# A change to a kernel

A Trainium2 kernel in raw Bass. Each change is traced through the code before it is run; then its result is given, and at the end why.

## The inputs

From the reference program:

~~~python
kernel_name = 'mk_adj_resnorm_d2_adj_256_531f40'
~~~

The reference program's inputs, by name, type and shape:

~~~text
x: float32 [8, 2048, 256]
adj: int32 [8, 2048, 2048]
L0_gnn_W: float32 [512, 256]
L0_gnn_b: float32 [256]
L1_gnn_W: float32 [256, 256]
L1_gnn_a1: float32 [32]
L1_gnn_a2: float32 [32]
L1_gnn_edge_emb: float32 [50, 8]
L1_gnn_ln_gamma: float32 [256]
L1_gnn_ln_beta: float32 [256]
~~~

## The kernel

This version passes the check below. Parts that the changes do not touch are left out, as marked.

~~~python
import numpy as np
import concourse.bass as bass
from concourse import mybir
from contextlib import ExitStack
F32 = mybir.dt.float32
BF16 = mybir.dt.bfloat16
I32 = mybir.dt.int32
ALU = mybir.AluOpType
ACT = mybir.ActivationFunctionType
AX = mybir.AxisListType.X
P = 128
B, N, C = 8, 2048, 256
H, DH = 8, 32
T = N // P
TOP = 25
PART = 13
LIST = 32
CH = N // 16
CAND = 16 * 8
ROW = C + H
MARK = 4096.0
FAR = -1.0e30
# ... lines 23 to 34 stand in the diff
    _at = RING_AT[-1] + SLOTS[len(RING_AT) - 1] if RING_AT else 0
    RING_AT.append(_at if _at + _k <= RING else 0)
RING_AT += [RING - SLOTS[-1] - SLOTS[-2], RING - SLOTS[-1]]
def _overlap(u, w):
    return RING_AT[u] < RING_AT[w] + SLOTS[w] and RING_AT[w] < RING_AT[u] + SLOTS[u]
BACK = [min(d for d in range(1, 5) if d == 4 or _overlap(u, (u - d) % T)) for u in range(T)]
SORT_AT = 12
LATE_AT = 4
def build(nc, x, adj, w0, b0, w1, a1, a2, emb, gamma, beta, out):
    ctx = ExitStack()
    with ctx:
# ... lines 46 to 51 left out
        def dram(name, width):
            return nc.dram_tensor(name, (B * N, width), F32).ap()
        agg_d = dram("agg_d", C)
        x1_d = dram("x1_d", C)
        table_d = dram("table_d", ROW)
        first_d = nc.dram_tensor("first_d", (N, ROW), F32).ap()
        att_d = dram("att_d", C)
# ... lines 59 to 61 left out
        adj_i = [sb(f"adj_i{q}", [P, N], I32) for q in range(2)]
        adj_h2 = sb("adj_h2", [P, 2 * N], BF16)
        adj_h = [adj_h2[:, N * q:N * (q + 1)] for q in range(2)]
# ... lines 65 to 72 left out
        wide = sb("wide", [P, T * ROW])
        moved = sb("moved", [P, T * LIST])
        fill = sb("fill", [P, T * LIST])
# ... lines 76 to 88 left out
        ring = sb("ring", [P, RING * ROW])
# ... lines 90 to 102 left out
        tab = [sb(f"tab{q}", [P, ROW]) for q in range(2)]
# ... lines 104 to 113 left out
        w1_s = sb("w1_s", [P, 2, ROW + H])
        b0_s = sb("b0_s", [1, C])
        b1_s = sb("b1_s", [1, ROW + H])
        a1_s = sb("a1_s", [P, DH])
        a2_s = sb("a2_s", [P, DH])
# ... lines 119 to 121 left out
        mark_h = sb("mark_h", [P, P], BF16)
        ones_h = sb("ones_h", [64, P], BF16)
        value_row = sb("value_row", [P, N])
        cols_h = sb("cols_h", [64, N], BF16)
# ... lines 126 to 140 left out
        cols_i = wide[:, N:2 * N].bitcast(I32)
        all_g = wide[:, 0:PART * C]
        mask = adj_i[1][:, :].bitcast(F32)
        heat = adj_h2[:, :].bitcast(F32)
        graph_tab = wide[:, :]
        heat_t = adj_i[0][:, :].bitcast(F32)
        score_p = [pb(f"score_p{h}", [P, N // 2]) for h in range(2)]
# ... lines 148 to 153 left out
        weights_ld = sem("weights_ld")
        consts_done = sem("consts_done")
        weights_done = sem("weights_done")
# ... lines 157 to 216 left out
        def need(eng, s, value):
            if not isinstance(value, int) or value > 0:
                eng.wait_ge(s, value)
        def hold(eng, s, value):
            if not isinstance(value, int):
                eng.wait_ge(s, value)
                eng.sem_inc(passed, 1)
            elif value > 0:
                eng.wait_ge(s, value)
        half, hl = T // 2, T // 2 * LIST
        def landed(eng, dma_sem, count, to):
            eng.wait_ge(dma_sem, count)
            eng.sem_clear(dma_sem)
            eng.sem_inc(to, 1)
        def tile_at(u, width):
            return ring[:, RING_AT[u] * ROW:RING_AT[u] * ROW + SLOTS[u] * width]
        def gathered(order_b, u):
            return 16 * (order_b * sum(SLOTS[u % 4::4]) + sum(SLOTS[u % 4:u + 1:4]))
        def two_back(n, t):
            return n - 1 if t else n
# ... lines 237 to 247 stand in the diff
            stage2(B - 1, True, True)
            stage2(B, False, True)
        block = ctx.enter_context(nc.Block())
        @block.sync
        def _(sp):
            sp.dma_start(w0_s[:, :, :], w0.rearrange("(c p) n -> p c n", p=P)).then_inc(weights_ld, 16)
            sp.dma_start(w1_s[:, :, 0:C], w1.rearrange("(c p) n -> p c n", p=P)).then_inc(weights_ld, 16)
            sp.dma_start(b0_s[:, :], b0.rearrange("(a n) -> a n", a=1)).then_inc(weights_ld, 16)
            sp.dma_start(a1_s[:, :], a1.rearrange("(a n) -> a n", a=1).broadcast_to([P, DH])).then_inc(weights_ld, 16)
            sp.dma_start(a2_s[:, :], a2.rearrange("(a n) -> a n", a=1).broadcast_to([P, DH])).then_inc(weights_ld, 16)
            sp.dma_start(gam[:, :], gamma.rearrange("(a n) -> a n", a=1).broadcast_to([P, C])).then_inc(weights_ld, 16)
            sp.dma_start(bet[:, :], beta.rearrange("(a n) -> a n", a=1).broadcast_to([P, C])).then_inc(weights_ld, 16)
            sp.wait_ge(consts_done, 1)
            sp.dma_start(b1_s[:, ROW:ROW + H], emb[1:2, :]).then_inc(weights_ld, 16)
            def load_adj(b, t):
                n, q = b * T + t, t % 2
                need(sp, cast_done, n - 1)
                sp.dma_start(adj_i[q][:, :], adj_rows[tile_rows(b, t), :]).then_inc(adj_ld[q], 16)
            def search_again(b):
                hold(sp, flag_ready, 2 * b + 1)
                over = sp.value_load(flag_i[0:1, bass.ds(2 * b, 1)])
                with sp.If(over > 0):
                    with sp.Fori(0, T) as t:
                        sp.wait_ge(again_used, b * T + t)
                        sp.dma_start(adj_i[0][:, :], adj_rows[bass.ds(b * N + t * P, P), :])\
# ... lines 273 to 277 left out
            def load_pair(b, t):
                n, q = b * T + t, t % 2
                if t == 0:
                    hold(sp, graph_out, b + 1)
                need(sp, x1_ready, two_back(n, t))
                sp.dma_start(pair[q][:, 0:C], x_rows[tile_rows(b, t), :]).then_inc(pair_ld[q], 16)
                sp.dma_start(pair[q][:, C:2 * C], agg_d[tile_rows(b, t), :]).then_inc(pair_ld[q], 16)
            def store_table(b, t):
                n, q = b * T + t, t % 2
                sp.wait_ge(tab_ready, n + 1)
                sp.dma_start(x1_d[tile_rows(b, t), :], x1[q][:, :]).then_inc(tab_out[q], 16)
                sp.dma_start(table_d[tile_rows(b, t), :], tab[q][:, :]).then_inc(tab_out[q], 16)
                if t == T - 1:
# ... lines 291 to 301 stand in the diff
                        if not t_f:
                            load_pair(b - 1, 0)
                        if t_f < T - 1:
                            load_pair(b - 1, t_f + 1)
# ... lines 306 to 317 stand in the diff
                hold(sp, flag_ready, 2 * b + 2)
                many = sp.value_load(flag_i[0:1, bass.ds(2 * b + 1, 1)])
                with sp.If(many > 0):
                    sp.dma_start(graph_tab.rearrange("p (t c) -> p t c", c=ROW),
                                 table_d[bass.ds(b * N, N), :].rearrange("(t p) c -> p t c", p=P))\
                        .then_inc(dense_dma, 16)
                    landed(sp, dense_dma, 16, dense_tab)
                    with sp.Fori(0, T) as t:
                        sp.wait_ge(dense_mask, b * T + t)
                        sp.dma_start(adj_i[0][:, :], adj_rows[bass.ds(b * N + t * P, P), :])\
# ... lines 328 to 330 left out
                        sp.dma_start(att_d[bass.ds(b * N + t * P, P), :], all_res[:, :])\
# ... lines 332 to 337 left out
            def load_pair2(b, t):
# ... lines 339 to 342 left out
                sp.dma_start(pair[q][:, 0:C], att_d[tile_rows(b, t), :]).then_inc(pair_ld[q], 16)
# ... lines 344 to 348 left out
            def stage2(b, reduce, finish):
                t_f = 0
                for u in range(T):
                    for _ in range(FINISH[u] if finish else 0):
# ... lines 353 to 360 left out
                if finish:
                    store_final(b - 1, T - 1)
            program(sp, stage1, bridge, stage2)
            for q in range(2):
                sp.wait_ge(final_out[q], 16 * B * T // 2)
        @block.gpsimd
        def _(pool):
            steps = 0
            def step(last):
                nonlocal steps
                steps += 1
# ... lines 372 to 399 stand in the diff
            assert steps == CONSTS
            redone = pool.alloc_register("redone")
            pool.reg_mov(redone, 0)
            def gather(b, u, table, width, order_b):
                n, before = order_b * T + u, order_b * T + u - BACK[u] + 1
                if table is x_rows:
                    hold(pool, rows_used0, before)
                elif isinstance(order_b, int) and order_b == B and u < BACK[u]:
                    pool.wait_ge(rows_used0, before)
                else:
                    hold(pool, rows_used, before - B * T)
                for k in range(SLOTS[u]):
                    at = u * LIST + k
                    pool.indirect_dma_start(
                        out=tile_at(u, width)[:, k * width:(k + 1) * width], out_offset=None, in_=table,
                        in_offset=bass.IndirectOffsetOnAxis(ap=idx_cur[:, at:at + 1], axis=0),
                        bounds_check=B * N - 1, oob_is_err=False).then_inc(rows_ld[u % 4], 16)
            def scatter(order_b, u, to):
                n, q = order_b * T + u, u % 2
                hold(pool, res_ready, n + 1)
                pool.indirect_dma_start(
                    out=to, out_offset=bass.IndirectOffsetOnAxis(ap=own_cur[:, u:u + 1], axis=0),
                    in_=res[q][:, :], in_offset=None, bounds_check=B * N - 1,
                    oob_is_err=False).then_inc(res_out[q], 16)
            def redo(b):
                hold(pool, flag_ready, 2 * b + 2)
                many = pool.value_load(flag_i[0:1, bass.ds(2 * b + 1, 1)])
                with pool.If(many > 0):
                    for q in range(2):
                        hold(pool, res_out[q], 16 * half * (b + 1))
                    with pool.Fori(0, T) as u:
                        for part, slots in enumerate((range(PART), range(PART, TOP))):
                            hold(pool, redo_idx, 2 * (b * T + u) + part + 1)
                            for i, k in enumerate(slots):
                                pool.indirect_dma_start(
                                    out=all_g[:, i * C:(i + 1) * C], out_offset=None, in_=x_rows,
                                    in_offset=bass.IndirectOffsetOnAxis(ap=all_idx[:, k:k + 1], axis=0),
                                    bounds_check=B * N - 1, oob_is_err=False).then_inc(redo_dma, 16)
# ... lines 438 to 441 left out
                        pool.indirect_dma_start(
                            out=agg_d, out_offset=bass.IndirectOffsetOnAxis(ap=all_own[:, :], axis=0),
                            in_=all_res[:, :], in_offset=None, bounds_check=B * N - 1,
                            oob_is_err=False).then_inc(redo_dma, 16)
                        pool.reg_add(redone, redone, 16)
                        pool.wait_ge(redo_dma, redone)
                        pool.sem_inc(redo_out, 1)
                with pool.Else():
                    pool.sem_inc(redo_ld, 2 * T)
                    pool.sem_inc(redo_out, T)
            def end_graph(order_b):
# ... lines 453 to 459 stand in the diff
                    if u == T // 2:
# ... lines 461 to 475 stand in the diff
                for u in range(1, T):
# ... lines 477 to 483 stand in the diff
                        hold(pool, early_ready, B + b + 1)
                        pool.wait_ge(table_ready, B)
                    if u == T // 2:
# ... lines 487 to 497 stand in the diff
        @block.scalar
        def _(act):
            def cast(b, t):
                n, q = b * T + t, t % 2
                act.wait_ge(adj_ld[q], 16 * (b * (T // 2) + t // 2 + 1))
                need(act, score_ready, 2 * n - 2)
                act.activation(adj_h[q], adj_i[q][:, :], ACT.Copy,
                               accum_out=degree[:, bass.ds(n, 1)]).then_inc(cast_done, 1)
            def finish_a(b, t):
                n = b * T + t
# ... lines 508 to 510 left out
            def finish_b(b, t):
# ... lines 512 to 518 left out
                act.activation(tab[q][:, :], wh_p[:, 0:ROW], ACT.Copy)
                act.activation(self_s[:, bass.ds(n * H, H)], wh_p[:, ROW:ROW + H], ACT.Copy)\
                    .then_inc(tab_ready, 1)
                if t == T - 1:
                    act.wait_ge(summed, n + 1)
                    act.activation(mean_wh[:, bass.ds(b * C, C)], sum_p[:, 0:C], ACT.Copy,
                                   scale=1.0 / N).then_inc(mean_ready, 1)
            def finish(b, t):
                finish_a(b, t)
                if t:
                    finish_b(b, t - 1)
                act.wait_ge(var_ready, b * T + t + 1)
# ... lines 531 to 544 stand in the diff
                    for _ in range(FINISH[u]):
                        finish(B - 1, t_f)
                        t_f += 1
                    exps(0, u)
            def exps(b, u):
                n, w = b * T + u, SLOTS[u] * H
                act.wait_ge(logits_ready, n + 1)
                act.activation(pr[:, 0:w], e[:, 0:w], ACT.Exp).then_inc(exp_ready, 1)
            def elu(b, t):
                n = b * T + t
                act.wait_ge(norm_ready, n + 1)
                act.activation(neg[:, :], z[:, :], ACT.Relu, scale=-1.0)
                act.drain()
# ... lines 558 to 561 left out
            def dense(b):
# ... lines 563 to 565 left out
                with act.If(many > 0):
                    with act.Fori(0, T) as t:
                        with act.Fori(0, H) as h:
# ... lines 569 to 581 left out
            def stage2(b, reduce, finish):
                t_f = 0
                dense(b - 1)
                for u in range(T):
                    if FINISH[u] and not t_f:
                        root(b - 1, 0)
                    if reduce:
                        exps(b, u)
                    for _ in range(FINISH[u]):
                        elu(b - 1, t_f)
                        t_f += 1
                        root(b - 1, t_f)
# ... lines 594 to 602 stand in the diff
                for h in range(2):
                    need(pe, score_used, 2 * n + h - 1)
                    for c in range(2):
                        o = score_p[h][:, 512 * c:512 * (c + 1)]
                        at = slice(1024 * h + 512 * c, 1024 * h + 512 * (c + 1))
                        pe.matmul(o, mark_h[:, :], adj_h[q][:, at], start=True, stop=False)
                        last = pe.matmul(o, ones_h[:, :], cols_h[:, at], start=False, stop=True)
                    last.then_inc(score_ready, 1)
            def sum_flag(k, col):
                pe.wait_ge(flag_put, k)
# ... lines 613 to 630 left out
            def finish_b(b, t):
# ... lines 632 to 639 left out
                pe.matmul(wh_p[:, 0:ROW + H], ones[0:1, :], b1_s[0:1, :], start=True, stop=False)
                for c in range(2):
                    last = pe.matmul(wh_p[:, 0:ROW + H], x1_t[:, P * c:P * (c + 1)], w1_s[:, c, :],
# ... lines 643 to 649 left out
            def finish(b, t):
                finish_a(b, t)
                if t:
                    finish_b(b, t - 1)
                if t == T - 1:
                    finish_b(b, t)
            def attend(b, u):
                n, q = (B + b) * T + u, u % 2
                pe.wait_ge(rows_weighted, b * T + u + 1)
                need(pe, res_ready, n - 1)
                for k in range(SLOTS[u]):
# ... lines 661 to 677 stand in the diff
                    for _ in range(FINISH[u]):
                        finish(B - 1, t_f)
                        t_f += 1
                    attend(0, u)
            def dense(b):
                hold(pe, dense_out, T * b)
                pe.wait_ge(flag_ready, 2 * b + 2)
                many = pe.value_load(flag_i[0:1, bass.ds(2 * b + 1, 1)])
                with pe.If(many > 0):
                    hold(pe, dense_tab, b + 1)
                    with pe.Fori(0, T) as t:
                        for h in range(H):
                            m = (b * T + t) * H + h
                            pe.wait_ge(dense_e, m)
                            for c in range(T):
                                last = pe.matmul(
                                    score_p[c // 8][:, P * (c % 8):P * (c % 8 + 1)],
                                    graph_tab[:, c * ROW + C + h:c * ROW + C + h + 1].broadcast_to([P, P]),
# ... lines 696 to 706 left out
                            for c in range(T):
                                last = pe.matmul(sum_p[:, h * DH:(h + 1) * DH],
                                                 heat_t[:, P * c:P * (c + 1)],
                                                 graph_tab[:, c * ROW + h * DH:c * ROW + (h + 1) * DH],
# ... lines 711 to 714 left out
                    pe.sem_inc(dense_turn, 4 * T * H)
                    pe.sem_inc(dense_att, T * H)
            def stage2(b, reduce, finish_):
                dense(b - 1)
                for u in range(T if reduce else 0):
                    attend(b, u)
            program(pe, stage1, bridge, stage2)
        @block.vector
        def _(dve):
            v = nc.vector
# ... lines 725 to 743 stand in the diff
                    settle()
                    if r < 3:
                        v.match_replace(src, put(r), src, 0.0)
                        settle()
            def search(b, t):
                n = b * T + t
                settle()
                for h in range(2):
                    hold(dve, score_ready, 2 * n + h + 1)
                    for c in range(8):
                        at = 8 * (8 * h + c)
                        last = v.max(cand[:, at:at + 8], score_p[h][:, CH * c:CH * (c + 1)])
                    last.then_inc(score_used, 1)
                settle()
                v.tensor_reduce(eighth[:, t:t + 1],
                                cand[:, :].rearrange("p (c k) -> p c k", k=8)[:, :, 7], AX, ALU.max)
                settle()
                top_lists(cand[:, :], lambda r: lists[:, t * LIST + 8 * r:t * LIST + 8 * r + 8])
            def search_again(b):
                settle()
                v.tensor_reduce(flag_in[:, 1:2], eighth[:, :], AX, ALU.max)
                settle()
                v.tensor_scalar(flag_in[:, 0:1], flag_in[:, 1:2], MARK, None, ALU.is_gt)\
# ... lines 767 to 772 left out
                with dve.If(over > 0):
                    with dve.Fori(0, T) as t:
                        dve.wait_ge(again_ld, b * T + t + 1)
                        v.tensor_tensor(wide[:, 0:N], adj_i[0][:, :], value_row[:, :], ALU.mult)\
                            .then_inc(again_used, 1)
                        settle()
                        top_lists(wide[:, 0:N], lambda r: top[:, 8 * r:8 * r + 8])
# ... lines 780 to 784 left out
            def sort(b):
                at, cur = bass.ds(b * T, T), bass.ds(b * T * LIST, T * LIST)
                v.scalar_tensor_tensor(key[:, :], degree[:, at], float(T), rev[:, :],
                                       ALU.mult, ALU.add)
# ... lines 789 to 796 left out
                v.tensor_tensor(pick, order[:, :].unsqueeze(2).broadcast_to([P, T, T]),
                                key[:, :].unsqueeze(1).broadcast_to([P, T, T]), ALU.is_equal)
                settle()
                for i in range(2):
                    prod = wide[:, 0:hl * T].rearrange("p (u k t) -> p u k t", k=LIST, t=T)
                    v.tensor_tensor(prod, pick[:, half * i:half * (i + 1), :].unsqueeze(2)
                                    .broadcast_to([P, half, LIST, T]),
                                    lists[:, :].rearrange("p (t k) -> p k t", k=LIST).unsqueeze(1)
                                    .broadcast_to([P, half, LIST, T]), ALU.mult)
                    settle()
                    v.tensor_reduce(moved[:, hl * i:hl * (i + 1)],
                                    wide[:, 0:hl * T].rearrange("p (a t) -> p a t", t=T), AX, ALU.add)
                    settle()
                prod2 = small[:, :].rearrange("p (u t) -> p u t", t=T)
                v.tensor_tensor(prod2, pick, tno[:, :].unsqueeze(1).broadcast_to([P, T, T]), ALU.mult)
                settle()
                v.tensor_reduce(tile_of[:, :], prod2, AX, ALU.add)
                settle()
                first = moved[:, :].rearrange("p (u k) -> p u k", k=LIST)[:, :, 0:1]\
                    .broadcast_to([P, T, LIST])
                m3 = moved[:, :].rearrange("p (u k) -> p u k", k=LIST)
                v.scalar_tensor_tensor(fill[:, :].rearrange("p (u k) -> p u k", k=LIST), m3, MARK,
                                       first, ALU.is_le, ALU.mult)
                v.tensor_tensor(order[:, :], order[:, :], tile_of[:, :], ALU.add)
                v.tensor_scalar(own[:, :], tile_of[:, :], float(P), row_p[:, 0:1], ALU.mult, ALU.add)
                settle()
                v.scalar_tensor_tensor(moved[:, :], moved[:, :], MARK, moved[:, :],
                                       ALU.is_gt, ALU.mult)
                v.tensor_scalar(deg_all[:, at], order[:, :], float(T - 1), 1.0 / T,
                                ALU.subtract, ALU.mult)
                v.tensor_scalar(own_all[:, at], own[:, :], base_b[:, bass.ds(b, 1)], None, ALU.add)
                settle()
                v.tensor_tensor(moved[:, :], moved[:, :], fill[:, :], ALU.add)
                v.tensor_scalar(low_all[:, at], deg_all[:, at], float(TOP), LOWEST, ALU.is_gt, ALU.mult)
                v.tensor_scalar(has_all[:, at], deg_all[:, at], 0.5, None, ALU.is_gt)
                v.tensor_scalar(hasnt_all[:, at], deg_all[:, at], 0.5, None, ALU.is_lt)
                v.tensor_tensor(key[:, :], deg_all[:, at], slots_c[:, :], ALU.subtract)
                settle()
                v.tensor_scalar(moved[:, :], moved[:, :], -1.0, MARK + N, ALU.mult, ALU.add)
                v.tensor_reduce(key2[:, 0:1], key[:, :], AX, ALU.max)
                settle()
                v.tensor_scalar(idx_all[:, cur], moved[:, :], float(N - 1), base_b[:, bass.ds(b, 1)],
                                ALU.min, ALU.add)
# ... lines 840 to 859 left out
            def max_tile(b, u):
                n, q, k = b * T + u, u % 2, SLOTS[u]
                settle()
                wait_rows(b, u)
                v.tensor_reduce(y[:, :], tile_at(u, C).rearrange("p (k c) -> p c k", c=C),
                                AX, ALU.max).then_inc(rows_used0, 1)
                hold(dve, res_out[q], 16 * (b * half + u // 2))
                settle()
                v.tensor_scalar(res[q][:, :], y[:, :], low_all[:, bass.ds(n, 1)],
                                has_all[:, bass.ds(n, 1)], ALU.max, ALU.mult).then_inc(res_ready, 1)
            def variance(src, j, last=None):
# ... lines 871 to 874 left out
                return v.tensor_scalar(var[:, j:j + 1], mv[:, 2 * j + 1:2 * j + 2], EPS, None, ALU.add)
            def normal(dst, src, j):
                return v.tensor_scalar(dst, src, mv[:, 2 * j:2 * j + 1], rstd[:, j:j + 1],
                                       ALU.subtract, ALU.mult)
            def finish_a(b, t):
# ... lines 880 to 882 left out
                v.scalar_tensor_tensor(z[:, :], lin_p[:, 0:C], 0.0, pair[q][:, 0:C], ALU.max, ALU.add)
# ... lines 884 to 893 left out
            def redo(b):
# ... lines 895 to 898 left out
                with dve.If(many > 0):
                    with dve.Fori(0, T) as u:
# ... lines 901 to 904 left out
                        v.drain().then_inc(redo_idx, 1)
                        hold(dve, redo_ld, 2 * n + 1)
                        v.tensor_reduce(y[:, :], all_g.rearrange("p (k c) -> p c k", c=C),
                                        AX, ALU.max)
                        v.drain().then_inc(redo_idx, 1)
                        hold(dve, redo_ld, 2 * n + 2)
                        v.tensor_reduce(y2[:, :], all_g[:, 0:(TOP - PART) * C]
                                        .rearrange("p (k c) -> p c k", c=C), AX, ALU.max)
                        settle()
                        v.tensor_tensor(y[:, :], y[:, :], y2[:, :], ALU.max)
                        settle()
                        v.tensor_scalar(all_res[:, :], y[:, :], low_all[:, bass.ds(n, 1)],
                                        has_all[:, bass.ds(n, 1)], ALU.max, ALU.mult)
                        v.drain().then_inc(redo_res, 1)
                with dve.Else():
# ... lines 920 to 943 stand in the diff
                        if i:
                            finish_a(b - 1, t_f)
                        finish_b(b - 1, t_f)
# ... lines 947 to 952 stand in the diff
                pick = picks[:, bass.ds(b * T * T, T * T)].rearrange("p (u t) -> p u t", t=T)
                v.tensor_tensor(prod, pick.unsqueeze(2).broadcast_to([P, T, H, T]),
                                self_s[:, bass.ds(b * T * H, T * H)]
                                .rearrange("p (t h) -> p h t", h=H).unsqueeze(1)
                                .broadcast_to([P, T, H, T]), ALU.mult)
                v.tensor_tensor(far_cur[:, :].rearrange("p (u k) -> p u k", k=LIST),
                                kno[:, :].unsqueeze(1).broadcast_to([P, T, LIST]),
                                deg_all[:, bass.ds(b * T, T)].unsqueeze(2).broadcast_to([P, T, LIST]),
                                ALU.is_ge)
                settle()
                v.tensor_reduce(self_cur[:, :], wide[:, 0:T * H * T].rearrange("p (a t) -> p a t", t=T),
                                AX, ALU.add)
                v.tensor_scalar(far_cur[:, :], far_cur[:, :], FAR, None, ALU.mult)
                settle()
            def weights(b, u, fb, ft):
                q, k = u % 2, SLOTS[u]
                g3 = tile_at(u, ROW).rearrange("p (k c) -> p k c", c=ROW)
# ... lines 970 to 975 left out
                if b is not None:
                    wait_rows(B + b, u)
                    v.tensor_tensor(e3, g3[:, :, C:ROW], self_cur[:, u * H:(u + 1) * H].unsqueeze(1)
                                    .broadcast_to([P, k, H]), ALU.add)
# ... lines 980 to 982 left out
                if b is not None:
                    v.scalar_tensor_tensor(e[:, 0:k * H], e[:, 0:k * H], 0.2, e[:, 0:k * H],
                                           ALU.mult, ALU.max)
# ... lines 986 to 990 left out
                if b is not None:
                    v.tensor_tensor(e3, e3, far_cur[:, u * LIST:u * LIST + k].unsqueeze(2)
                                    .broadcast_to([P, k, H]), ALU.add)
                if item:
                    v.tensor_tensor(z[:, :], z[:, :], gam[:, :], ALU.mult)
                settle()
                if b is not None:
                    v.tensor_reduce(mx[:, :], e3.rearrange("p k h -> p h k"), AX, ALU.max)
                if item:
                    v.tensor_tensor(z[:, :], z[:, :], bet[:, :], ALU.add).then_inc(norm_ready, 1)
                if b is not None:
                    settle()
                    v.tensor_tensor(e3, e3, mx[:, :].unsqueeze(1).broadcast_to([P, k, H]),
                                    ALU.subtract).then_inc(logits_ready, 1)
            def combine(b, u):
# ... lines 1006 to 1008 left out
                v.scalar_tensor_tensor(res[q][:, :], mean_wh[:, bass.ds(b * C, C)],
                                       hasnt_all[:, bass.ds(n, 1)], att_p[q], ALU.mult, ALU.add)\
                    .then_inc(res_ready, 1)
            def attend(b, u, fb, ft):
                item = ft is not None
                if b is not None:
                    n, q, k = b * T + u, u % 2, SLOTS[u]
                    g3 = tile_at(u, ROW).rearrange("p (k c) -> p k c", c=ROW)
# ... lines 1017 to 1020 left out
                    v.tensor_reduce(su[:, :], p3.rearrange("p k h -> p h k"), AX, ALU.add)
# ... lines 1022 to 1024 left out
                if item:
                    hold(dve, elu_ready, fb * T + ft + 1)
                    v.scalar_tensor_tensor(y2[:, :], z[:, :], 0.0, neg[:, :], ALU.max, ALU.add)
                settle()
                if b is not None:
                    v.tensor_scalar(su[:, :], su[:, :], has_all[:, bass.ds(n, 1)], None, ALU.mult)
                if item:
                    v.scalar_tensor_tensor(y2[:, :], y2[:, :], -1.0, pair[ft % 2][:, C:2 * C],
                                           ALU.add, ALU.add).then_inc(pair_used, 1)
                settle()
                if b is not None:
                    v.tensor_tensor(p3, p3, su[:, :].unsqueeze(1).broadcast_to([P, k, H]), ALU.mult)
# ... lines 1037 to 1042 left out
                if b is not None:
                    g4 = g3[:, :, 0:C].rearrange("p k (h d) -> p k h d", d=DH)
                    v.tensor_tensor(g4, g4, p3.unsqueeze(3).broadcast_to([P, k, H, DH]), ALU.mult)\
                        .then_inc(rows_weighted, 1)
                if item:
# ... lines 1048 to 1050 left out
                    for j in range(0 if ft < T - 1 else 1, 2):
                        v.tensor_scalar(var[:, j:j + 1], mv[:, 2 * j + 1:2 * j + 2], EPS, None, ALU.add)
                    v.drain().then_inc(var_ready, 1)
# ... lines 1054 to 1062 left out
            def dense(b):
                hold(dve, dense_out, T * b)
                v.drain().then_inc(dense_go, 1)
                hold(dve, flag_ready, 2 * b + 2)
                many = dve.value_load(flag_i[0:1, bass.ds(2 * b + 1, 1)])
                with dve.If(many > 0):
                    with dve.Fori(0, T) as t:
# ... lines 1070 to 1072 left out
                        v.tensor_scalar(mask, adj_i[0][:, :], -FAR, FAR, ALU.mult, ALU.add)\
                            .then_inc(dense_mask, 1)
                        settle()
                        with dve.Fori(0, H) as h:
# ... lines 1077 to 1079 left out
                            for g in range(2):
                                v.tensor_scalar(heat[:, 1024 * g:1024 * (g + 1)], score_p[g][:, :],
                                                self_s[:, bass.ds(m, 1)], None, ALU.add)
                            settle()
                            v.scalar_tensor_tensor(heat, heat, 0.2, heat, ALU.mult, ALU.max)
                            settle()
                            v.tensor_tensor(heat, heat, mask, ALU.add)
                            settle()
                            v.tensor_reduce(peak[:, :], heat, AX, ALU.max)
                            settle()
                            v.tensor_scalar(peak[:, :], peak[:, :], -1.0, None, ALU.mult)
                            v.drain().then_inc(dense_e, 1)
# ... lines 1092 to 1097 left out
                        v.tensor_scalar(su[:, :], su[:, :], lone[:, 0:1], None, ALU.mult)
                        settle()
                        v.tensor_tensor(y[:, :].rearrange("p (h d) -> p h d", d=DH),
                                        sum_p[:, 0:C].rearrange("p (h d) -> p h d", d=DH),
                                        su[:, :].unsqueeze(2).broadcast_to([P, H, DH]), ALU.mult)
                        settle()
                        v.scalar_tensor_tensor(all_res[:, :], mean_wh[:, bass.ds(b * C, C)],
                                               lone[:, 1:2], y[:, :], ALU.mult, ALU.add)
                        v.drain().then_inc(dense_res, 1)
# ... lines 1107 to 1111 left out
            def bridge():
# ... lines 1113 to 1115 left out
                for u in range(T):
# ... lines 1117 to 1129 left out
                    if u == SORT_AT:
                        early_lists(1, B + 1)
            def stage2(b, reduce, finish):
                t_f = 0
                if reduce:
                    graph_terms(b)
                if isinstance(b, int) and b == B:
# ... lines 1137 to 1140 left out
                rb = b if reduce else None
                for u in range(T):
                    if reduce and u == LATE_AT:
                        late_lists(b, B + b)
                    if FINISH[u] and not t_f:
# ... lines 1146 to 1148 left out
                        v.drain().then_inc(var_ready, 1)
# ... lines 1150 to 1153 left out
                    for _ in range(1, FINISH[u]):
# ... lines 1155 to 1157 left out
                    if reduce and u == SORT_AT and not (isinstance(b, int) and b == B - 1):
                        early_lists(b + 1, B + b + 1)
                last_norm(b - 1)
            program(dve, stage1, bridge, stage2)
_INS = ["x", "adj", "L0_gnn_W", "L0_gnn_b", "L1_gnn_W", "L1_gnn_a1", "L1_gnn_a2",
        "L1_gnn_edge_emb", "L1_gnn_ln_gamma", "L1_gnn_ln_beta"]
def kernel(**inputs):
# ... lines 1165 to 1175 left out
    out = nc.dram_tensor("out_dram", (B, N, C), _mybir.dt.float32, kind="ExternalOutput").ap()
# ... lines 1177 to 1179 left out
~~~

## The check

Each version is built for the chip and then run in the instruction-level simulator with its race detector on. The run must end, and the outputs must be finite and agree with the reference within bounds. A version can fail by a data race, a semaphore race, a deadlock, NaN or inf, wrong values, a read of memory that it has not written, or a refusal by the build. The simulator fills memory that was never written with NaN and refuses most reads of bytes that still belong to an earlier tile.

## Change 1, to the kernel above

~~~diff
--- before.py
+++ after.py
@@ -23,12 +23,16 @@
 LOWEST = -3.0e38
 EPS = 1e-5
 SLOTS = [25, 19, 17, 15, 14, 13, 13, 12, 12, 11, 11, 10, 10, 9, 8, 8]
-SEARCH = [2, 2, 2, 2, 1, 1, 1, 1, 1, 1, 1, 1, 0, 0, 0, 0]
+SEARCH = [3, 2, 2, 1, 1, 1, 1, 1, 1, 1, 1, 1, 0, 0, 0, 0]
 FINISH = [0, 1, 1, 1, 1, 1, 1, 1, 1, 1, 1, 1, 1, 1, 1, 2]
-def ahead(u, lead):
-    done = min(sum(SEARCH[:u]) + lead, T) if u else 0
-    return range(done, min(sum(SEARCH[:u + 1]) + lead, T))
+def ahead(b, u, lead, search, more):
+    begun = 0 if isinstance(b, int) and b == -1 else lead
+    done = min(sum(SEARCH[:u]) + lead, T) if u else begun
+    here = range(done, min(sum(SEARCH[:u + 1]) + lead, T)) if search else []
+    then = range(lead) if more and u == SORT_AT + 1 else []
+    return [(b + 1, t) for t in here] + [(b + 2, t) for t in then]
 CONSTS = 22 + T
+SCORE_CONSTS = 8
 RING = sum(SLOTS[:3])
 RING_AT = []
 for _k in SLOTS[:-2]:
@@ -237,11 +241,12 @@
         def tile_rows(b, t):
             return bass.ds(b * N + t * P, P)
         def program(eng, stage1, bridge, stage2):
-            stage1(-1, True, False, False)
-            stage1(0, True, True, False)
-            with eng.Fori(1, B - 1) as b:
-                stage1(b, True, True, True)
-            stage1(B - 1, False, True, True)
+            stage1(-1, True, False, False, True)
+            stage1(0, True, True, False, True)
+            with eng.Fori(1, B - 2) as b:
+                stage1(b, True, True, True, True)
+            stage1(B - 2, True, True, True, False)
+            stage1(B - 1, False, True, True, False)
             bridge()
             with eng.Fori(1, B - 1) as b:
                 stage2(b, True, True)
@@ -291,11 +296,9 @@
                     for q in range(2):
                         sp.wait_ge(tab_out[q], 16 * T * (b + 1))
                     sp.sem_inc(table_ready, 1)
-            def stage1(b, search, reduce, finish):
+            def stage1(b, search, reduce, finish, more):
                 t_f = 0
                 for u in range(T):
-                    for t in ahead(u, 4) if search else []:
-                        load_adj(b + 1, t)
                     if search and u == SORT_AT:
                         search_again(b + 1)
                     for _ in range(FINISH[u] if finish else 0):
@@ -306,12 +309,14 @@
                         if t_f:
                             store_table(b - 1, t_f - 1)
                         t_f += 1
+                    for at in ahead(b, u, 4, search, more):
+                        load_adj(*at)
                 if finish:
                     store_table(b - 1, T - 1)
             def bridge():
                 sp.wait_ge(table_ready, 1)
                 sp.dma_start(first_d, table_d[0:N, :]).then_inc(first_out, 16)
-                stage1(B, False, False, True)
+                stage1(B, False, False, True, False)
             def dense(b):
                 hold(sp, graph_out, B + b + 1)
                 hold(sp, dense_go, b + 1)
@@ -372,28 +377,29 @@
                 last.then_inc(consts_done, 1)
                 pool.wait_ge(consts_done, steps)
             step(pool.memset(b1_s[:, :], 0.0))
+            step(pool.memset(mark_h[:, :], 0.0))
+            step(pool.memset(ones_h[:, :], 1.0))
+            step(pool.memset(cols_i[0:64, :], 0))
+            step(pool.affine_select(out=mark_h[:, :], in_=mark_h[:, :], compare_op=ALU.not_equal,
+                                    fill=MARK, base=0, pattern=[[-1, P]], channel_multiplier=1))
+            step(pool.iota(cols_i[0:1, :], pattern=[[-8, N // 8], [0, 8]], base=N, channel_multiplier=0))
+            step(pool.iota(cols_i[32:33, :], pattern=[[0, N // 8], [-1, 8]], base=0, channel_multiplier=0))
+            step(pool.tensor_copy(cols_h[:, :], cols_i[0:64, :]))
+            assert steps == SCORE_CONSTS
             step(pool.memset(ident[:, :], 0.0))
             step(pool.memset(ones[:, :], 1.0))
-            step(pool.memset(mark_h[:, :], 0.0))
-            step(pool.memset(ones_h[:, :], 1.0))
-            step(pool.memset(cols_i[:, :], 0))
             for u in range(T):
                 step(pool.memset(slots_c[:, u:u + 1], float(SLOTS[u])))
             step(pool.iota(c_i[:, 0:T], pattern=[[1, T]], base=0, channel_multiplier=0))
             step(pool.iota(c_i[:, T:T + LIST], pattern=[[1, LIST]], base=0, channel_multiplier=0))
             step(pool.iota(c_i[:, 48:49], pattern=[[0, 1]], base=0, channel_multiplier=1))
             step(pool.iota(c_i[:, 49:49 + B], pattern=[[N, B]], base=0, channel_multiplier=0))
-            step(pool.iota(cols_i[0:1, :], pattern=[[-8, N // 8], [0, 8]], base=N, channel_multiplier=0))
-            step(pool.iota(cols_i[32:33, :], pattern=[[0, N // 8], [-1, 8]], base=0, channel_multiplier=0))
             step(pool.affine_select(out=ident[:, :], in_=ident[:, :], compare_op=ALU.not_equal,
                                     fill=1.0, base=0, pattern=[[-1, P]], channel_multiplier=1))
-            step(pool.affine_select(out=mark_h[:, :], in_=mark_h[:, :], compare_op=ALU.not_equal,
-                                    fill=MARK, base=0, pattern=[[-1, P]], channel_multiplier=1))
             step(pool.tensor_copy(tno[:, :], c_i[:, 0:T]))
             step(pool.tensor_copy(kno[:, :], c_i[:, T:T + LIST]))
             step(pool.tensor_copy(row_p[:, :], c_i[:, 48:49]))
             step(pool.tensor_copy(base_b[:, :], c_i[:, 49:49 + B]))
-            step(pool.tensor_copy(cols_h[:, :], cols_i[0:64, :]))
             step(pool.iota(cols_i[:, :], pattern=[[-1, N]], base=int(MARK) + N, channel_multiplier=0))
             step(pool.tensor_copy(value_row[:, :], cols_i[:, :]))
             step(pool.tensor_scalar(rev[:, :], tno[:, :], -1.0, float(T - 1), ALU.mult, ALU.add))
@@ -453,7 +459,7 @@
                 for q in range(2):
                     hold(pool, res_out[q], 16 * (T // 2) * (order_b + 1))
                 pool.sem_inc(graph_out, 1)
-            def stage1(b, search, reduce, finish):
+            def stage1(b, search, reduce, finish, more):
                 for u in range(T if reduce else 0):
                     if u == 0:
                         hold(pool, early_ready, b + 1)
@@ -461,15 +467,17 @@
                         hold(pool, late_ready, b + 1)
                     gather(b, u, x_rows, C, b)
                     if u == 0 and finish:
+                        scatter(b - 1, T - 2, agg_d)
                         scatter(b - 1, T - 1, agg_d)
                         redo(b - 1)
                         end_graph(b - 1)
-                    if u:
-                        scatter(b, u - 1, agg_d)
+                    if u > 1:
+                        scatter(b, u - 2, agg_d)
             def bridge():
                 pool.wait_ge(early_ready, B + 1)
                 pool.wait_ge(first_out, 16)
                 gather(0, 0, first_d, ROW, B)
+                scatter(B - 1, T - 2, agg_d)
                 scatter(B - 1, T - 1, agg_d)
                 redo(B - 1)
                 end_graph(B - 1)
@@ -477,7 +485,8 @@
                     if u == T // 2:
                         pool.wait_ge(late_ready, B + 1)
                     gather(0, u, first_d, ROW, B)
-                    scatter(B, u - 1, att_d)
+                    if u > 1:
+                        scatter(B, u - 2, att_d)
             def stage2(b, reduce, finish):
                 for u in range(T if reduce else 0):
                     if u == 0:
@@ -487,11 +496,13 @@
                         hold(pool, late_ready, B + b + 1)
                     gather(b, u, table_d, ROW, B + b)
                     if u == 0 and finish:
+                        scatter(B + b - 1, T - 2, att_d)
                         scatter(B + b - 1, T - 1, att_d)
                         end_graph(B + b - 1)
-                    if u:
-                        scatter(B + b, u - 1, att_d)
+                    if u > 1:
+                        scatter(B + b, u - 2, att_d)
                 if finish and not reduce:
+                    scatter(B + b - 1, T - 2, att_d)
                     scatter(B + b - 1, T - 1, att_d)
                     end_graph(B + b - 1)
             program(pool, stage1, bridge, stage2)
@@ -531,14 +542,14 @@
                 act.activation(std[:, 0:1], var[:, 0:1], ACT.Sqrt).then_inc(std_ready, 1)
                 if t == T - 1:
                     finish_b(b, t)
-            def stage1(b, search, reduce, finish_):
+            def stage1(b, search, reduce, finish_, more):
                 t_f = 0
                 for u in range(T):
-                    for t in ahead(u, 2) if search else []:
-                        cast(b + 1, t)
                     for _ in range(FINISH[u] if finish_ else 0):
                         finish(b - 1, t_f)
                         t_f += 1
+                    for at in ahead(b, u, 2, search, more):
+                        cast(*at)
             def bridge():
                 t_f = 0
                 for u in range(T):
@@ -594,9 +605,7 @@
             program(act, stage1, bridge, stage2)
         @block.tensor
         def _(pe):
-            pe.wait_ge(consts_done, CONSTS)
-            pe.wait_ge(weights_ld, 16 * 8)
-            pe.wait_ge(weights_done, 1)
+            pe.wait_ge(consts_done, SCORE_CONSTS)
             def scores(b, t):
                 n, q = b * T + t, t % 2
                 pe.wait_ge(cast_done, n + 1)
@@ -661,17 +670,23 @@
                     last = pe.matmul(att_p[q], ident[:, :], tile_at(u, ROW)[:, k * ROW:k * ROW + C],
                                      start=(k == 0), stop=(k == SLOTS[u] - 1))
                 last.then_inc(rows_used, 1)
-            def stage1(b, search, reduce, finish_):
+            def stage1(b, search, reduce, finish_, more):
                 t_f = 0
+                begin = isinstance(b, int) and b == -1
                 for u in range(T):
-                    for t in ahead(u, 1) if search else []:
-                        scores(b + 1, t)
                     if search and u == SORT_AT:
+                        if begin:
+                            pe.wait_ge(consts_done, CONSTS)
                         sum_flag(2 * b + 3, 0)
                         sum_flag(2 * b + 4, 1)
                     for _ in range(FINISH[u] if finish_ else 0):
                         finish(b - 1, t_f)
                         t_f += 1
+                    for at in ahead(b, u, 1, search, more):
+                        scores(*at)
+                if begin:
+                    pe.wait_ge(weights_ld, 16 * 8)
+                    pe.wait_ge(weights_done, 1)
             def bridge():
                 t_f = 0
                 for u in range(T):
@@ -725,19 +740,19 @@
             def settle():
                 v.drain()
             v.memset(var[:, :], 1.0)
-            dve.wait_ge(weights_ld, 16 * 8)
-            for a_s, to in ((a2_s, C), (a1_s, ROW)):
-                for c in range(2):
-                    prod = wide[:, C * c:C * (c + 1)].rearrange("p (h d) -> p h d", d=DH)
-                    v.tensor_tensor(prod, w1_s[:, c, 0:C].rearrange("p (h d) -> p h d", d=DH),
-                                    a_s[:, :].unsqueeze(1).broadcast_to([P, H, DH]), ALU.mult)
-                settle()
-                for c in range(2):
-                    prod = wide[:, C * c:C * (c + 1)].rearrange("p (h d) -> p h d", d=DH)
-                    v.tensor_reduce(w1_s[:, c, to:to + H], prod, AX, ALU.add)
-                settle()
-            v.drain().then_inc(weights_done, 1)
-            dve.wait_ge(consts_done, CONSTS)
+            def score_weights():
+                dve.wait_ge(weights_ld, 16 * 8)
+                for a_s, to in ((a2_s, C), (a1_s, ROW)):
+                    settle()
+                    for c in range(2):
+                        prod = wide[:, C * c:C * (c + 1)].rearrange("p (h d) -> p h d", d=DH)
+                        v.tensor_tensor(prod, w1_s[:, c, 0:C].rearrange("p (h d) -> p h d", d=DH),
+                                        a_s[:, :].unsqueeze(1).broadcast_to([P, H, DH]), ALU.mult)
+                    settle()
+                    for c in range(2):
+                        prod = wide[:, C * c:C * (c + 1)].rearrange("p (h d) -> p h d", d=DH)
+                        v.tensor_reduce(w1_s[:, c, to:to + H], prod, AX, ALU.add)
+                v.drain().then_inc(weights_done, 1)
             def top_lists(src, put):
                 for r in range(4):
                     v.max(put(r), src)
@@ -920,24 +935,28 @@
                     dve.sem_inc(redo_idx, 2 * T)
                     dve.sem_inc(redo_res, T)
                 settle()
-            def stage1(b, search_, reduce, finish):
+            def stage1(b, search_, reduce, finish, more):
                 t_s = t_f = 0
                 for u in range(T):
-                    for _ in range(SEARCH[u] if search_ else 0):
-                        search(b + 1, t_s)
-                        t_s += 1
                     if search_ and u == SORT_AT:
+                        if isinstance(b, int) and b == -1:
+                            dve.wait_ge(consts_done, CONSTS)
                         search_again(b + 1)
                         sort(b + 1)
                         settle()
                         early_lists(b + 1, b + 1)
                     if reduce and u == LATE_AT:
                         late_lists(b, b)
-                    if reduce:
+                    if reduce and u:
                         max_tile(b, u)
                     f = FINISH[u] if finish else 0
                     if f:
                         finish_a(b - 1, t_f)
+                    for _ in range(SEARCH[u] if search_ else 0):
+                        search(b + 1, t_s)
+                        t_s += 1
+                    if reduce and not u:
+                        max_tile(b, u)
                     if finish and u == 0:
                         redo(b - 1)
                     for i in range(f):
@@ -947,6 +966,8 @@
                         t_f += 1
                     if u == SORT_AT and reduce and not search_:
                         early_lists(0, B)
+                if isinstance(b, int) and b == -1:
+                    score_weights()
             def graph_terms(b):
                 settle()
                 prod = wide[:, 0:T * H * T].rearrange("p (u h t) -> p u h t", h=H, t=T)
~~~

### Trace

1. The diff, in order.
 - `SEARCH`, `ahead`, `SCORE_CONSTS = 8`: a new search schedule, and prefetch of graph b+2 at u=13.
 - `program`: the loop becomes 1..B-3, with `stage1(B-2)` unrolled and a `more` argument.
 - SP `stage1`: `load_adj` (`adj_i`, `adj_ld`) moves behind pair loads and table stores.
 - Pool constants: reordered; the `cols_i` memset shrinks to 64 partitions.
 - Pool scatters: lag two tiles instead of one (`res`, `own_cur`, `res_out`, `graph_out`).
 - ACT and PE: casts and scores come after `finish`; PE waits for 8 constants first and for the weights later.
 - DVE: `score_weights` moves to the end of `stage1(-1)`; the CONSTS wait moves to u=12; searches sit between `finish_a` and `finish_b`; `max_tile(b,0)` follows the searches.

2. Is every tile loaded, cast and scored exactly once? `SEARCH` sums to 3+2+2+9=16. For b=-1, `begun` is 0, so PE at u=0 covers 0..3, and u=1 covers 4,5. With `more`, u=13 gives (b+2, 0..lead-1). `stage1(0)` then begins graph 1 at `lead`. With B=8 the loop runs b=1..5, and b=5 prefetches graph 7. `stage1(6)` begins graph 7 at `lead` with `more` False; `stage1(7)` searches nothing. No tile is doubled or missed.

3. Do the constants arrive before use? Pool steps: b1_s, mark_h, ones_h, cols_i memset, affine_select, two iotas and the copy make 8. The rest is 2+16+4+1+4+3=30, total 38 = 22+16. `cols_h` reads `cols_i[0:64]`, all zeroed before rows 0 and 32 are filled; each `step` waits for completion. The later full iota of `cols_i` follows the `cols_h` copy. PE scores read `mark_h`, `ones_h` and `cols_h` only, after `wait_ge(consts_done, SCORE_CONSTS)`. All increments come from Pool, one step at a time, so 8 has a single meaning.

4. Does DVE read a constant too early, or touch `wide` while Pool writes `cols_i` there? `search` touches `score_p`, `cand`, `eighth` and `lists`. `wide`, `value_row` and `rev` enter at `search_again` and `sort`, behind `dve.wait_ge(consts_done, CONSTS)` at u=12. PE has its own CONSTS wait before `sum_flag`.

5. The weights. SP issues seven DMAs, waits for constant 1 (the `b1_s` memset) and issues the eighth: 128. `score_weights` waits 128 and settles at the top of each pass, so the second products follow the first reductions and the first follow the sort stage. The Trainium skill warns that a VectorE pipeline flush between operations does not itself make a same-engine read-after-write safe; here explicit `v.drain()` calls separate product from reduction. PE waits `weights_ld` and `weights_done` at the end of `stage1(-1)`; its first `finish` and `attend` come later. DVE's own `gam` and `bet` reads also follow its 128 wait.

6. Can the prefetch at u=13 overwrite a live buffer? With n=16(b+2): `load_adj` tile 3 needs `cast_done` n+2, that is casts through tile 1, which ACT prefetches. `cast` tile 1 needs `score_ready` 2n, the previous graph's tile 15. `scores` tile 0 needs `score_used` 2n+h-1, freed by the search of tile 15 at u=11. `degree` is indexed by n and `lists` is next rewritten by the next stage's searches. SP and PE pass `search_again` and `sum_flag` at u=12 first. The rest of `search_again` in SP is left out; in program order the next load already followed it directly at the -1 to 0 boundary.

7. Could the new order close a cycle among SP, ACT, PE and DVE? At middle u, let S be the searches through u. SP's last load index S+3 needs S+2 casts; ACT at u supplies S+2. The last cast needs S score tiles; PE supplies S+1. PE's last score needs S searches, which DVE does at u. DVE needs `finish_a(t)`, whose pair was loaded at SP's earlier trip (or before `load_adj` at t=0), and PE runs `finish` before its scores. At u=1 DVE searches tiles 3,4: PE scored 3 at u=0, and tile 4 was cast at u=0, so PE scores it after `finish(0)`. At u=2 tile 6 was cast at u=1; PE's `finish_b(0)` needs DVE work from u=1. `store_table(t-1)` needs ACT's `finish_b(t-1)`, again fed by DVE at u-1. Each edge goes to an earlier trip or an earlier line of the same trip.

8. Do lagged scatters deadlock? `max_tile(u)` waits for scatter u-2, issued after `gather(u)`. That gather waits for `max_tile(u-BACK[u])`, at most u-1, whose scatter u-3 follows `gather(u-1)`. At u=15 scatter 13 is issued in the same trip. `max_tile(b,0)` waits for scatter 14 of b-1, issued after `gather(b,0)`, whose `early_ready` came from u=12 of the former stage. In the bridge, `early_ready` B+1 is likewise given at u=12, before scatters 14 and 15 are required.

9. Is `own_cur` overwritten while a late scatter reads it? Columns 14 and 15 are read in the next stage's u=0. `late_lists` runs at u=4, after `max_tile(b,1)` has held `res_out[1]` at 16·8·b and `max_tile(b,0)` has held `res_out[0]` at the same count, so both landed. The skill says only the full DMA count proves landing, and these are full counts. `early_lists` at u=12 follows `max_tile(9)`, which waited for scatter 7, and `max_tile(8)`, which waited for 6. In stage 2 the waits of `combine` are left out; its printed calls do not show a different rule.

10. Are all scatters issued before each graph closes? `stage1` and `bridge` issue 0..13 in their own graph and 14, 15 before `redo` and `end_graph`. `stage2(B)` with no reduction issues both before `end_graph`. `res_out` therefore reaches 16·8 per graph per parity. Scatter n waits for `res_ready`, which follows DVE's wait on n-2, so two increments of one parity are not in flight together.

11. Does searching between `finish_a` and `finish_b` disturb state? `search` writes `cand`, `eighth` and `lists`; the shown finish data are `z`, `mv`, `var`, `rstd` and `pair`. `max_tile(b,0)` still precedes `redo`, which reuses `y`. No shared write appears.

12. No fault has been found. The riskiest new access is the late read of `own_cur` columns 14 and 15, closed by the `hold(dve, res_out[q], ...)` in `max_tile`. Left-out waits in the list and combine helpers leave some doubt. The forecast is a pass.

Verdict before the run: it passes the check (chance of passing: 80 in 100).

### Result

The version passed the check.

## Why change 1 passed

A near version deadlocked:

~~~text
DeadlockException: Deadlock detected!
simulate(): machine quiescent with 5 timeline(s) still parked — deadlock:
  Core 0: PE waits for SP, SP waits for ACT, ACT waits for PE.
  The program has branches, so an instruction said to be still to come may never run.
  Core 0: PE is stuck at I-9873 (EventSemaphore, just before kernel.py:632): pair_ld0 (Sem145) is 0 and must be >= 32. SP I-263 (DMACopy, kernel.py:288) would add 16, but comes 8 instructions after I-22355, where SP is stuck; 111 more instructions would add to it.
[cut]
~~~

From that version to this one:

~~~diff
--- before.py
+++ after.py
@@ -300,6 +300,4 @@
                 t_f = 0
                 for u in range(T):
-                    for at in ahead(b, u, 4, search, more) if u <= SORT_AT else []:
-                        load_adj(*at)
                     if search and u == SORT_AT:
                         search_again(b + 1)
@@ -312,5 +310,5 @@
                             store_table(b - 1, t_f - 1)
                         t_f += 1
-                    for at in ahead(b, u, 4, search, more) if u > SORT_AT else []:
+                    for at in ahead(b, u, 4, search, more):
                         load_adj(*at)
                 if finish:
~~~

The easiest break is SP's order in `stage1`. The change moves ACT's `cast(*at)` behind `finish(b - 1, t_f)`, so a cast in a trip now depends on the pair load for that trip's finish.

The near version kept `load_adj` first while `u <= SORT_AT`. In the first finishing stage, at u=1, SP next loads tile 7, which by `need(sp, cast_done, n - 1)` needs six casts of that graph. ACT had issued five by the end of u=0 (two prefetched in the stage before and three at u=0); its sixth stands behind `finish` of tile 0, which needs PE. The message shows PE stuck with `pair_ld0` at 0, needing 32, and the DMACopy I-263 eight instructions after SP's stuck point. It closes the ring: PE on SP, SP on ACT, ACT on PE. That SP's wait is `cast_done` is likely; the message does not name it.

In the passing version `load_pair(b - 1, 0)` and `load_pair(b - 1, t_f + 1)` precede `for at in ahead(b, u, 4, search, more):`. Pair 0 is then requested before SP blocks, and later pairs a trip ahead. In the old kernel ACT's cast-before-finish order protected the early `load_adj`. The rule comes from the code's in-order engine streams, confirmed by the message.

On a chip. No chip run of this version is shown, and a pass in the simulator leaves that open.

The trace in hindsight. The forecast was right. Step 7 decided it: "or before load_adj at t=0" is exactly the order the near version lacked, though it passed in a parenthesis and the risk was not named; step 12 ranked `own_cur` as riskiest instead.

Recounted: 16 searches, 8+30=38 constants, 128 for eight weight loads, last load index S+3 against S+2 casts.

Steps 6, 7, 9 and 11 rested partly on left-out lines: the rest of `search_again`, the finish bodies, and `combine` and the list helpers. The pass settles these doubts for the simulator run only.

To carry over. When one engine's work is moved behind a wait, recheck every other engine that feeds it: at the first trip, a load that waits on the moved work must not stand ahead of the load that the moved work now needs.
